# A change to a kernel

A Trainium2 kernel in raw Bass. Each change is traced through the code before it is run; then its result is given, and at the end why.

## The inputs

The reference program's inputs, by name, type and shape:

~~~text
dense_ctx: float32 [512, 16]
ids: int32 [512, 39]
tbl_0: float32 [1000, 64]
tbl_1: float32 [12500, 64]
tbl_2: float32 [125000, 64]
tbl_3: float32 [12500, 64]
tbl_4: float32 [1000, 64]
tbl_5: float32 [12500, 64]
tbl_6: float32 [125000, 64]
tbl_7: float32 [1250, 64]
tbl_8: float32 [125000, 64]
tbl_9: float32 [1250, 64]
tbl_10: float32 [12500, 64]
tbl_11: float32 [1250, 64]
tbl_12: float32 [1250, 64]
tbl_13: float32 [1000, 64]
tbl_14: float32 [12500, 64]
tbl_15: float32 [1250, 64]
tbl_16: float32 [1000, 64]
tbl_17: float32 [1250, 64]
tbl_18: float32 [12500, 64]
tbl_19: float32 [1000, 64]
tbl_20: float32 [1000, 64]
tbl_21: float32 [1250, 64]
tbl_22: float32 [1250, 64]
tbl_23: float32 [1250, 64]
tbl_24: float32 [1250, 64]
tbl_25: float32 [12500, 64]
tbl_26: float32 [1250, 64]
tbl_27: float32 [1250, 64]
tbl_28: float32 [1250, 64]
tbl_29: float32 [1250, 64]
tbl_30: float32 [1250, 64]
tbl_31: float32 [1250, 64]
tbl_32: float32 [1250, 64]
tbl_33: float32 [1250, 64]
tbl_34: float32 [1000, 64]
tbl_35: float32 [1000, 64]
tbl_36: float32 [1000, 64]
tbl_37: float32 [1000, 64]
tbl_38: float32 [1250, 64]
W_top1: float32 [757, 512]
b_top1: float32 [512]
W_top2: float32 [512, 256]
b_top2: float32 [256]
W_top3: float32 [256, 1]
~~~

## The kernel

This version passes the check below.

~~~python
from contextlib import ExitStack
import numpy as np
import concourse.bass as bass
from concourse import mybir
P = 128
B = 512
D = 64
FIELDS = 39
DENSE = 16
PARTS = 3
SMALL_ROWS = 1280
CMAX = SMALL_ROWS // P
N1, N2 = 512, 256
NB1, NB2 = N1 // P, N2 // P
TILES = B // P
GROUP = 4
QUAD = 32
HALF = B // 2
assert PARTS * CMAX <= QUAD
RANGES = [(0, 256), (256, 384), (384, 512)]
SNAP_AFTER = [3, 5, 6, 7]
FOLD = ()
FOLDED = 8
def plan(rows):
    small = sorted((f for f in range(FIELDS) if rows[f] <= SMALL_ROWS), key=lambda f: (-rows[f], f))
    big = [f for f in range(FIELDS) if rows[f] > SMALL_ROWS]
    cols = [-(-rows[f] // P) for f in small]
    groups = []
    at = 0
    while at < len(small):
        n = 1
        while n < GROUP and at + n < len(small) and cols[at + n] == cols[at]:
            n += 1
        groups.append((at, n, cols[at]))
        at += n
    ns, nb = len(small), len(big)
    known = []
    for i in range(ns):
        g = next(g for g, (f0, n, _) in enumerate(groups) if i < f0 + n)
        known.append(next(s for s, last in enumerate(SNAP_AFTER) if g <= last))
    ss = [(("s", i), ("s", j)) for j in range(ns) for i in range(j)]
    sb = [(("s", i), ("b", j)) for i in range(ns) for j in range(nb)]
    bb = [(("b", i), ("b", j)) for j in range(nb) for i in range(j)]
    half = len(SNAP_AFTER) // 2
    def stage(pair):
        return max(known[x[1]] for x in pair if x[0] == "s")
    pairs = [p for p in ss if stage(p) < half] + bb + [p for p in sb if stage(p) < half]
    for s in range(half, len(SNAP_AFTER)):
        pairs += [p for p in ss + sb if stage(p) == s]
    sizes = [sum(1 for p in ss if stage(p) == 0), P, P, P, P]
    sizes.append(len(pairs) - sum(sizes))
    assert max(sizes[:-1]) <= P and sizes[-1] + DENSE <= P
    chunks, at = [], 0
    for n in sizes:
        chunks.append(pairs[at:at + n])
        at += n
    needs = [max(stage(p) for p in chunk if p[0][0] == "s") for chunk in chunks]
    return small, big, cols, groups, chunks, needs
def selectors(chunks, ns, nb):
    use = []
    for c, chunk in enumerate(chunks):
        for side in (0, 1):
            for kind in "sb":
                if any(pair[side][0] == kind for pair in chunk):
                    use.append((c, side, kind))
    return use
def build(nc, rows, idx_big, ids_small, tables, big_tables, dense, w1, w2, vectors, ident_c, group_c, add_c,
          select_c, out):
    f32, bf16, i32 = mybir.dt.float32, mybir.dt.bfloat16, mybir.dt.int32
    ALU = mybir.AluOpType
    ACT = mybir.ActivationFunctionType
    AX = mybir.AxisListType
    small, big, cols, groups, chunks, needs = plan(rows)
    NS, NBIG, NG, NCH = len(small), len(big), len(groups), len(chunks)
    KS, KB = PARTS * NS, PARTS * NBIG
    col0 = [sum(cols[:f]) for f in range(NS + 1)]
    uses = selectors(chunks, NS, NBIG)
    early = [c for c in range(NCH) if all(b[0] == "s" for _, b in chunks[c])]
    late = [c for c in range(NCH) if c not in early]
    picks = [(c, 0, B) for c in early] + [(c, a, b) for a, b in RANGES for c in late]
    E, L = len(early), len(late)
    assert max(b - a for a, b in RANGES) <= HALF and max(FOLD, default=0) <= SNAP_AFTER[0]
    assert len(early) == 2 and len(late) == 4 and len(SNAP_AFTER) == 4 and SNAP_AFTER[-1] == NG - 1
    NP5 = len(chunks[-1])
    V_P, V_C, V_B1, V_B2, V_W3 = 0, 1, 2, 2 + NB1, 2 + NB1 + NB2
    with ExitStack() as ctx:
        def sb(name, shape, dt):
            return ctx.enter_context(nc.sbuf_tensor(name, shape, dt))
        def sem(name):
            return ctx.enter_context(nc.semaphore(name))
        table = sb("table", [P, col0[NS] * D], f32)
        row_sum = sb("row_sum", [P, col0[NS]], f32)
        rest = sb("rest", [P, 2, GROUP * CMAX], f32)
        parts = sb("parts", [P, NS, QUAD], bf16)
        ids_s = sb("ids_s", [P, B], i32)
        row_i = sb("row_i", [P, B], i32)
        col_i = sb("col_i", [P, B], i32)
        row_b = sb("row_b", [P, B], bf16)
        col_b = sb("col_b", [P, B], bf16)
        row_all = sb("row_all", [P, 2, GROUP, B], bf16)
        col_all = sb("col_all", [P, 2, B], bf16)
        onehot = sb("onehot", [P, NS, B], bf16)
        col_mask = sb("col_mask", [P, NG, B], bf16)
        masked = sb("masked", [P, 2, B], bf16)
        stack_s = sb("stack_s", [KS, len(SNAP_AFTER), B], bf16)
        idx = sb("idx", [P, TILES * NBIG], i32)
        rows_b = sb("rows_b", [P, TILES, NBIG, D], f32)
        sum_b = sb("sum_b", [P, TILES, NBIG], f32)
        rest_b = sb("rest_b", [P, TILES, NBIG], f32)
        parts_b = sb("parts_b", [P, TILES, PARTS, NBIG], bf16)
        stack_b = sb("stack_b", [KB, B], bf16)
        factor = sb("factor", [P, 2, B], f32)
        z = sb("z", [P, NCH, B], f32)
        w1_s = sb("w1_s", [P, NCH, N1], f32)
        w2_s = sb("w2_s", [P, NB1, N2], f32)
        vec = sb("vec", [P, V_W3 + NB2], f32)
        ident = sb("ident", [P, P], bf16)
        group_rows = sb("group_rows", [NS, NG * P], bf16)
        add_cols = sb("add_cols", [P, NG * KS], bf16)
        select = sb("select", [KS, len(uses) * P], bf16)
        ident_f = sb("ident_f", [P, P], f32)
        h1 = sb("h1", [P, NB1, B], f32)
        h2 = sb("h2", [P, NB2, B], f32)
        y = sb("y", [1, B], f32)
        bank = [ctx.enter_context(nc.psum_tensor(f"bank{i}", [P, 2, B], f32)) for i in range(2)]
        low = [bank[0][:, 0, :], bank[0][:, 1, :], bank[1][:, 0, :], bank[1][:, 1, :]]
        high = [ctx.enter_context(nc.psum_tensor(f"bank{i}", [P, B], f32)) for i in range(4, 8)]
        PICK, STACK = high[0], high[2]
        SEL_A, SEL_B = high[1], high[3]
        SEL = (SEL_A, SEL_B)
        sel_b = [x[:, :].rearrange("p (s c n) -> p s c n", s=2, c=2) for x in (SEL_A, SEL_B)]
        def adder(g):
            return add_cols[:, g * KS:(g + 1) * KS]
        def selector(c, side, kind, m):
            u = uses.index((c, side, kind))
            return select[0:KS if kind == "s" else KB, u * P:u * P + m]
        ids_in, idx_in, ident_in, vec_in, group_in = (
            sem("ids_in"), sem("idx_in"), sem("ident_in"), sem("vec_in"), sem("group_in"))
        add_in, select_in, dense_in, w2_in = sem("add_in"), sem("select_in"), sem("dense_in"), sem("w2_in")
        w1_in = [sem(f"w1_in{c}") for c in range(NCH)]
        ident_made = sem("ident_made")
        table_in = [sem(f"table_in{g}") for g in range(NG)]
        gathered = [sem(f"gathered{t}") for t in range(TILES)]
        out_written = sem("out_written")
        parts_zeroed = sem("parts_zeroed")
        ids_cut, ids_cut_b = sem("ids_cut"), sem("ids_cut_b")
        row_spread, row_copied = sem("row_spread"), sem("row_copied")
        col_spread, col_copied = sem("col_spread"), sem("col_copied")
        onehot_made, mask_made = sem("onehot_made"), sem("mask_made")
        rows_summed, high_made, rest_made, mid_made, parts_made = (
            sem("rows_summed"), sem("high_made"), sem("rest_made"), sem("mid_made"), sem("parts_made"))
        folded = sem("folded")
        picked, masked_made, stacked, snapped = sem("picked"), sem("masked_made"), sem("stacked"), sem("snapped")
        big_summed, big_high, big_rest, big_mid, big_parts = (
            sem("big_summed"), sem("big_high"), sem("big_rest"), sem("big_mid"), sem("big_parts"))
        big_turned, big_stacked = sem("big_turned"), sem("big_stacked")
        selected, factor_copied, z_made = sem("selected"), sem("factor_copied"), sem("z_made")
        l1_done, h1_made, l2_done, h2_made, l3_done, y_made = (
            sem("l1_done"), sem("h1_made"), sem("l2_done"), sem("h2_made"), sem("l3_done"), sem("y_made"))
        block = ctx.enter_context(nc.Block())
        def factors(k):
            c, a, b = picks[k]
            if b - a > HALF:
                return SEL_A[:, 0:b - a], SEL_B[:, 0:b - a]
            return SEL[k % 2][:, 0:b - a], SEL[k % 2][:, HALF:HALF + b - a]
        @block.sync
        def _(sp):
            def load_table(g):
                f0, n, c = groups[g]
                for f in range(f0, f0 + n):
                    for h in range(2):
                        a, b = (col0[f] + h * c // 2) * D, (col0[f] + (h + 1) * c // 2) * D
                        sp.dma_start(table[:, a:b], tables[:, a:b]).then_inc(table_in[g], 16)
            def load_w1(c):
                sp.dma_start(w1_s[:, c, :], w1[:, c, :]).then_inc(w1_in[c], 16)
            sp.dma_start(ids_s[:, :], ids_small).then_inc(ids_in, 16)
            sp.dma_start(vec[:, :], vectors).then_inc(vec_in, 16)
            load_table(0)
            sp.dma_start(add_cols[:, :], add_c).then_inc(add_in, 16)
            for g in range(1, NG):
                load_table(g)
                if g == 2:
                    sp.dma_start(select[:, :], select_c).then_inc(select_in, 16)
                if g == 3:
                    load_w1(0)
                if g == 5:
                    load_w1(1)
            for c in range(2, NCH):
                load_w1(c)
            sp.dma_start(z[NP5:NP5 + DENSE, NCH - 1, :], dense).then_inc(dense_in, 16)
            sp.dma_start(w2_s[:, :, :], w2).then_inc(w2_in, 16)
            sp.wait_ge(y_made, len(RANGES))
            sp.dma_start(out.rearrange("b one -> one b"), y[:, :]).then_inc(out_written, 16)
            sp.wait_ge(out_written, 16)
        @block.gpsimd
        def _(pool):
            pool.wait_ge(idx_in, 16)
            for t in range(TILES):
                for f in range(NBIG):
                    k = t * NBIG + f
                    nc.gpsimd.indirect_dma_start(
                        rows_b[:, t, f, :], None, big_tables[f],
                        bass.IndirectOffsetOnAxis(ap=idx[:, k:k + 1], axis=0)).then_inc(gathered[t], 16)
        @block.scalar
        def _(act):
            act.dma_start(idx[:, :], idx_big).then_inc(idx_in, 16)
            act.dma_start(ident[:, :], ident_c).then_inc(ident_in, 16)
            act.dma_start(group_rows[:, :], group_c).then_inc(group_in, 16)
            def copy_spread(g):
                _, n, _ = groups[g]
                if g >= 2:
                    act.wait_ge(onehot_made, g - 1)
                act.wait_ge(row_spread, g + 1)
                for h in range(2):
                    m = min(2, n - 2 * h)
                    if m > 0:
                        i = nc.scalar.copy(row_all[:, g % 2, 2 * h:2 * h + m, :], bank[h][:, 0:m, :])
                i.then_inc(row_copied, 1)
                act.wait_ge(col_spread, g + 1)
                if g >= 2:
                    act.wait_ge(mask_made, g - 1)
                q = n * QUAD
                nc.scalar.copy(col_all[0:q, g % 2, :], SEL_B[0:q, :]).then_inc(col_copied, 1)
            def snap(s):
                act.wait_ge(stacked, SNAP_AFTER[s] + 1)
                nc.scalar.copy(stack_s[:, s, :], STACK[0:KS, :]).then_inc(snapped, 1)
            def copy_factor(k):
                c, a, b = picks[k]
                m = len(chunks[c])
                act.wait_ge(selected, k + 1)
                if k >= 2:
                    act.wait_ge(z_made, k - 1)
                nc.scalar.copy(factor[0:m, k % 2, 0:b - a], factors(k)[0][0:m]).then_inc(factor_copied, 1)
            def sum_big(t):
                act.wait_ge(gathered[t], 16 * NBIG)
                for f in range(NBIG):
                    i = nc.scalar.activation(rows_b[:, t, f, :], rows_b[:, t, f, :], ACT.Copy,
                                             accum_out=sum_b[:, t, f:f + 1])
                i.then_inc(big_summed, 1)
            def copy_turned(r):
                a, b = RANGES[r]
                act.wait_ge(big_turned, r + 1)
                nc.scalar.copy(stack_b[:, a:b], factors(E + r * L)[0][0:KB]).then_inc(big_stacked, 1)
            def relu1(r):
                a, b = RANGES[r]
                for n in range(NB1):
                    act.wait_ge(l1_done, r * NB1 + n + 1)
                    nc.scalar.activation(h1[:, n, a:b], low[n][:, a:b], ACT.Relu,
                                         bias=vec[:, V_B1 + n:V_B1 + n + 1]).then_inc(h1_made, 1)
            def relu2(r):
                a, b = RANGES[r]
                for m in range(NB2):
                    act.wait_ge(l2_done, r * NB2 + m + 1)
                    nc.scalar.activation(h2[:, m, a:b], (PICK, STACK)[m][:, a:b], ACT.Relu,
                                         bias=vec[:, V_B2 + m:V_B2 + m + 1]).then_inc(h2_made, 1)
            def copy_y(r):
                a, b = RANGES[r]
                act.wait_ge(l3_done, r + 1)
                nc.scalar.copy(y[:, a:b], PICK[0:1, a:b]).then_inc(y_made, 1)
            copy_spread(0)
            act.wait_ge(ident_in, 16)
            nc.scalar.copy(ident_f[:, :], ident[:, :]).then_inc(ident_made, 1)
            for g in range(1, 6):
                copy_spread(g)
            act.wait_ge(vec_in, 16)
            sum_big(0)
            copy_spread(6)
            snap(0)
            copy_spread(7)
            sum_big(1)
            copy_factor(0)
            snap(1)
            copy_factor(1)
            copy_turned(0)
            copy_factor(2)
            snap(2)
            copy_factor(3)
            snap(3)
            copy_factor(4)
            copy_factor(5)
            sum_big(2)
            copy_turned(1)
            relu1(0)
            copy_factor(6)
            copy_factor(7)
            relu2(0)
            copy_factor(8)
            copy_factor(9)
            copy_y(0)
            copy_turned(2)
            relu1(1)
            copy_factor(10)
            copy_factor(11)
            relu2(1)
            copy_factor(12)
            copy_factor(13)
            copy_y(1)
            relu1(2)
            relu2(2)
            copy_y(2)
        @block.vector
        def _(dve):
            nc.vector.memset(parts[:, :, :], 0.0).then_inc(parts_zeroed, 1)
            dve.wait_ge(ids_in, 16)
            nc.vector.tensor_single_scalar(row_i[:, :], ids_s[:, :], P - 1, ALU.bitwise_and).then_inc(ids_cut, 1)
            nc.vector.tensor_single_scalar(col_i[:, :], ids_s[:, :], 7, ALU.logical_shift_right).then_inc(ids_cut, 1)
            dve.wait_ge(ids_cut, 1)
            nc.vector.tensor_copy(row_b[:, :], row_i[:, :]).then_inc(ids_cut_b, 1)
            dve.wait_ge(ids_cut, 2)
            nc.vector.tensor_copy(col_b[:, :], col_i[:, :]).then_inc(ids_cut_b, 1)
            dve.wait_ge(vec_in, 16)
            def make_onehot(g):
                f0, n, _ = groups[g]
                dve.wait_ge(row_copied, g + 1)
                nc.vector.tensor_scalar(onehot[:, f0:f0 + n, :], row_all[:, g % 2, 0:n, :], vec[:, V_P:V_P + 1],
                                        None, ALU.is_equal).then_inc(onehot_made, 1)
            def make_mask(g):
                q = groups[g][1] * QUAD
                dve.wait_ge(col_copied, g + 1)
                nc.vector.tensor_scalar(col_mask[0:q, g, :], col_all[0:q, g % 2, :], vec[0:q, V_C:V_C + 1],
                                        None, ALU.is_equal).then_inc(mask_made, 1)
            def sum_rows(g):
                f0, n, c = groups[g]
                a, b = col0[f0], col0[f0 + n]
                if g in FOLD:
                    dve.wait_ge(folded, FOLD.index(g) + 1)
                    src = SEL_A[:, 0:(b - a) * FOLDED].rearrange("p (r e) -> p r e", e=FOLDED)
                else:
                    dve.wait_ge(table_in[g], 32 * n)
                    src = table[:, a * D:b * D].rearrange("p (r d) -> p r d", d=D)
                nc.vector.tensor_reduce(row_sum[:, a:b], src, AX.X, ALU.add).then_inc(rows_summed, 1)
            def split_sums(g, step):
                f0, n, c = groups[g]
                s = row_sum[:, col0[f0]:col0[f0 + n]].rearrange("p (f c) -> p f c", c=c)
                part = [parts[:, f0:f0 + n, k * CMAX:k * CMAX + c] for k in range(PARTS)]
                r = rest[:, g % 2, 0:n * c].rearrange("p (f c) -> p f c", c=c)
                if step == 0:
                    dve.wait_ge(rows_summed, g + 1)
                    if g == 0:
                        dve.wait_ge(parts_zeroed, 1)
                    nc.vector.tensor_copy(part[0], s).then_inc(high_made, 1)
                elif step == 1:
                    dve.wait_ge(high_made, g + 1)
                    nc.vector.tensor_tensor(r, s, part[0], ALU.subtract).then_inc(rest_made, 1)
                elif step == 2:
                    dve.wait_ge(rest_made, g + 1)
                    nc.vector.tensor_copy(part[1], r).then_inc(mid_made, 1)
                else:
                    dve.wait_ge(mid_made, g + 1)
                    nc.vector.tensor_tensor(part[2], r, part[1], ALU.subtract).then_inc(parts_made, 1)
            def mask_picked(g):
                q = groups[g][1] * QUAD
                dve.wait_ge(mask_made, g + 1)
                dve.wait_ge(picked, g + 1)
                if g >= 2:
                    dve.wait_ge(stacked, g - 1)
                nc.vector.tensor_tensor(masked[0:q, g % 2, :], PICK[0:q, :], col_mask[0:q, g, :],
                                        ALU.mult).then_inc(masked_made, 1)
            def multiply(k):
                c, a, b = picks[k]
                m = len(chunks[c])
                dve.wait_ge(factor_copied, k + 1)
                nc.vector.tensor_tensor(z[0:m, c, a:b], factor[0:m, k % 2, 0:b - a], factors(k)[1][0:m],
                                        ALU.mult).then_inc(z_made, 1)
            def sum_big(t):
                dve.wait_ge(gathered[t], 16 * NBIG)
                nc.vector.tensor_reduce(sum_b[:, t, :], rows_b[:, t, :, :], AX.X, ALU.add).then_inc(big_summed, 1)
            def split_big(r):
                a, b = (x // P for x in RANGES[r])
                s = sum_b[:, a:b, :]
                dve.wait_ge(big_summed, b)
                nc.vector.tensor_copy(parts_b[:, a:b, 0, :], s).then_inc(big_high, 1)
                dve.wait_ge(big_high, r + 1)
                nc.vector.tensor_tensor(rest_b[:, a:b, :], s, parts_b[:, a:b, 0, :], ALU.subtract).then_inc(big_rest, 1)
                dve.wait_ge(big_rest, r + 1)
                nc.vector.tensor_copy(parts_b[:, a:b, 1, :], rest_b[:, a:b, :]).then_inc(big_mid, 1)
                dve.wait_ge(big_mid, r + 1)
                nc.vector.tensor_tensor(parts_b[:, a:b, 2, :], rest_b[:, a:b, :], parts_b[:, a:b, 1, :],
                                        ALU.subtract).then_inc(big_parts, 1)
            make_onehot(0)
            make_mask(0)
            make_onehot(1)
            make_mask(1)
            for g in range(NG):
                sum_rows(g)
                if g == 6:
                    multiply(0)
                if g == 7:
                    split_big(0)
                split_sums(g, 0)
                if g >= 1:
                    mask_picked(g - 1)
                split_sums(g, 1)
                if g + 2 < NG:
                    make_onehot(g + 2)
                split_sums(g, 2)
                if g + 2 < NG:
                    make_mask(g + 2)
                if g == 7:
                    multiply(1)
                split_sums(g, 3)
            mask_picked(NG - 1)
            for k in range(2, 6):
                multiply(k)
            split_big(1)
            for k in range(6, 10):
                multiply(k)
            sum_big(TILES - 1)
            split_big(2)
            for k in range(10, 14):
                multiply(k)
        @block.tensor
        def _(pe):
            def spread(g):
                f0, n, _ = groups[g]
                if g >= 1:
                    pe.wait_ge(row_copied, g)
                for j in range(n):
                    q = slice(j * QUAD, (j + 1) * QUAD)
                    k = j * QUAD + f0 + j
                    i = nc.tensor.matmul(low[j], ident[q, k:k + 1].broadcast_to([QUAD, P]), row_b[q, :],
                                         start=True, stop=True)
                i.then_inc(row_spread, 1)
                if g == 0:
                    pe.wait_ge(group_in, 16)
                if g >= 1:
                    pe.wait_ge(col_copied, g)
                i = nc.tensor.matmul(SEL_B[0:n * QUAD, :], group_rows[:, g * P:g * P + n * QUAD],
                                     col_b[0:NS, :], start=True, stop=True)
                i.then_inc(col_spread, 1)
            def fold(g):
                f0, n, _ = groups[g]
                a, b = col0[f0], col0[f0 + n]
                pe.wait_ge(table_in[g], 32 * n)
                if g == FOLD[0]:
                    pe.wait_ge(ident_made, 1)
                else:
                    pe.wait_ge(rows_summed, FOLD[FOLD.index(g) - 1] + 1)
                src = table[:, a * D:b * D].rearrange("p (r q e) -> p r q e", q=D // FOLDED, e=FOLDED)
                for q in range(D // FOLDED):
                    i = nc.tensor.matmul(SEL_A[:, 0:(b - a) * FOLDED], ident_f[:, :], src[:, :, q, :],
                                         start=q == 0, stop=q == D // FOLDED - 1)
                i.then_inc(folded, 1)
            def pick(g):
                f0, n, _ = groups[g]
                pe.wait_ge(onehot_made, g + 1)
                pe.wait_ge(parts_made, g + 1)
                if g >= 1:
                    pe.wait_ge(masked_made, g)
                for j in range(n):
                    i = nc.tensor.matmul(PICK[j * QUAD:(j + 1) * QUAD, :], parts[:, f0 + j, :], onehot[:, f0 + j, :],
                                         start=True, stop=True)
                i.then_inc(picked, 1)
            def stack(g):
                q = groups[g][1] * QUAD
                if g == 0:
                    pe.wait_ge(add_in, 16)
                pe.wait_ge(masked_made, g + 1)
                done = sum(1 for last in SNAP_AFTER if last < g)
                if done:
                    pe.wait_ge(snapped, done)
                nc.tensor.matmul(STACK[0:KS, :], adder(g)[0:q, :], masked[0:q, g % 2, :],
                                 start=g == 0, stop=g == NG - 1, skip_group_check=True).then_inc(stacked, 1)
            def free_banks(k):
                if k == 0:
                    pe.wait_ge(col_copied, NG)
                    if FOLD:
                        pe.wait_ge(rows_summed, FOLD[-1] + 1)
                elif k <= E:
                    pe.wait_ge(z_made, k)
                else:
                    pe.wait_ge(z_made, k - 1)
            def select_pairs(k):
                c, a, b = picks[k]
                m, s = len(chunks[c]), needs[c]
                pe.wait_ge(snapped, s + 1)
                if k == 0:
                    pe.wait_ge(select_in, 16)
                if k >= E:
                    pe.wait_ge(big_stacked, (k - E) // L + 1)
                free_banks(k)
                for side, to in enumerate(factors(k)):
                    mine = [kind for kind in "sb" if (c, side, kind) in uses]
                    for kind in mine:
                        src = stack_s[:, s, a:b] if kind == "s" else stack_b[:, a:b]
                        i = nc.tensor.matmul(to[0:m], selector(c, side, kind, m), src,
                                             start=kind == mine[0], stop=kind == mine[-1])
                i.then_inc(selected, 1)
            def turn_big(r):
                a, b = RANGES[r]
                pe.wait_ge(big_parts, r + 1)
                free_banks(E + r * L)
                to = factors(E + r * L)[0]
                for t in range(a // P, b // P):
                    i = nc.tensor.matmul(to[0:KB, t * P - a:(t + 1) * P - a], parts_b[:, t, :, :], ident[:, :],
                                         start=True, stop=True)
                i.then_inc(big_turned, 1)
            def layer1(k):
                c, a, b = picks[k]
                if k == 0:
                    pe.wait_ge(row_copied, NG)
                if c == NCH - 1:
                    pe.wait_ge(dense_in, 16)
                pe.wait_ge(w1_in[c], 16)
                pe.wait_ge(z_made, k + 1)
                rows_c = len(chunks[c]) + (DENSE if c == NCH - 1 else 0)
                for n in range(NB1):
                    if k > E and (k - E) % L == 0:
                        pe.wait_ge(h1_made, ((k - E) // L - 1) * NB1 + n + 1)
                    w = nc.tensor.matmul(low[n][:, a:b], w1_s[0:rows_c, c, n * P:(n + 1) * P], z[0:rows_c, c, a:b],
                                         start=c == 0, stop=c == NCH - 1, skip_group_check=True)
                    if c == NCH - 1:
                        w.then_inc(l1_done, 1)
            def layer2(r):
                a, b = RANGES[r]
                if r == 0:
                    pe.wait_ge(w2_in, 16)
                else:
                    pe.wait_ge(y_made, r)
                for m in range(NB2):
                    for n in range(NB1):
                        pe.wait_ge(h1_made, r * NB1 + n + 1)
                        w = nc.tensor.matmul((PICK, STACK)[m][:, a:b], w2_s[:, n, m * P:(m + 1) * P], h1[:, n, a:b],
                                             start=n == 0, stop=n == NB1 - 1)
                    w.then_inc(l2_done, 1)
            def layer3(r):
                a, b = RANGES[r]
                for m in range(NB2):
                    pe.wait_ge(h2_made, (r + 1) * NB2)
                    w = nc.tensor.matmul(PICK[0:1, a:b], vec[:, V_W3 + m:V_W3 + m + 1], h2[:, m, a:b],
                                         start=m == 0, stop=m == NB2 - 1)
                w.then_inc(l3_done, 1)
            pe.wait_ge(ident_in, 16)
            pe.wait_ge(ids_cut_b, 2)
            spread(0)
            spread(1)
            spread(2)
            pick(0)
            spread(3)
            stack(0)
            pick(1)
            spread(4)
            stack(1)
            pick(2)
            spread(5)
            stack(2)
            pick(3)
            spread(6)
            stack(3)
            pick(4)
            spread(7)
            stack(4)
            pick(5)
            select_pairs(0)
            stack(5)
            pick(6)
            layer1(0)
            select_pairs(1)
            stack(6)
            pick(7)
            turn_big(0)
            layer1(1)
            select_pairs(2)
            select_pairs(3)
            stack(7)
            layer1(2)
            layer1(3)
            select_pairs(4)
            select_pairs(5)
            layer1(4)
            turn_big(1)
            layer1(5)
            select_pairs(6)
            select_pairs(7)
            layer2(0)
            layer1(6)
            select_pairs(8)
            layer1(7)
            select_pairs(9)
            layer3(0)
            layer1(8)
            turn_big(2)
            layer1(9)
            select_pairs(10)
            select_pairs(11)
            layer2(1)
            layer1(10)
            select_pairs(12)
            layer1(11)
            select_pairs(13)
            layer3(1)
            layer1(12)
            layer1(13)
            layer2(2)
            layer3(2)
def kernel(**inputs):
    import ml_dtypes
    import concourse.bacc as bacc
    from concourse.bass_utils import run_bass_kernel_spmd
    x = {k: np.asarray(v) for k, v in inputs.items()}
    tbl = [x[f"tbl_{f}"] for f in range(FIELDS)]
    rows = [t.shape[0] for t in tbl]
    small, big, cols, groups, chunks, _ = plan(rows)
    NS, NBIG = len(small), len(big)
    KS, KB = PARTS * NS, PARTS * NBIG
    padded = []
    for f, c in zip(small, cols):
        t = np.concatenate([tbl[f], np.zeros((c * P - rows[f], D), tbl[f].dtype)])
        padded.append(t.reshape(c, P, D).transpose(1, 0, 2).reshape(P, c * D))
    tables = np.concatenate(padded, axis=1)
    ids = x["ids"]
    ids_small = np.zeros((P // QUAD, QUAD, B), ids.dtype)
    ids_small[:, :NS] = ids[:, small].T
    ids_small = ids_small.reshape(P, B)
    idx_big = np.ascontiguousarray(ids[:, big].reshape(TILES, P, NBIG).transpose(1, 0, 2).reshape(P, TILES * NBIG))
    upper = {pair: k for k, pair in enumerate(zip(*np.triu_indices(FIELDS, k=1)))}
    field = {("s", i): f for i, f in enumerate(small)}
    field.update({("b", i): f for i, f in enumerate(big)})
    W = x["W_top1"]
    w1 = np.zeros((P, len(chunks), N1), W.dtype)
    for c, chunk in enumerate(chunks):
        at = [upper[tuple(sorted((field[a], field[b])))] for a, b in chunk]
        w1[:len(at), c] = W[at]
    w1[len(chunks[-1]):len(chunks[-1]) + DENSE, -1] = W[W.shape[0] - DENSE:]
    w2 = np.ascontiguousarray(x["W_top2"].reshape(NB1, P, N2).transpose(1, 0, 2))
    slot = np.arange(P) % QUAD
    column = np.where(slot < PARTS * CMAX, slot % CMAX, -1)
    vectors = np.concatenate([
        np.arange(P, dtype=np.float32)[:, None], column.astype(np.float32)[:, None],
        x["b_top1"].reshape(NB1, P).T, x["b_top2"].reshape(NB2, P).T, x["W_top3"].reshape(NB2, P).T], axis=1)
    ident = np.eye(P, dtype=ml_dtypes.bfloat16)
    group_rows = np.zeros((NS, len(groups) * P), ml_dtypes.bfloat16)
    for g, (f0, n, _) in enumerate(groups):
        for j in range(n):
            group_rows[f0 + j, g * P + j * QUAD:g * P + (j + 1) * QUAD] = 1
    uses = selectors(chunks, NS, NBIG)
    add_cols = np.zeros((P, len(groups) * KS), ml_dtypes.bfloat16)
    for g, (f0, n, _) in enumerate(groups):
        for j in range(n):
            for q in range(PARTS * CMAX):
                add_cols[j * QUAD + q, g * KS + q // CMAX * NS + f0 + j] = 1
    select = np.zeros((KS, len(uses) * P), ml_dtypes.bfloat16)
    for u, (c, side, kind) in enumerate(uses):
        for m, pair in enumerate(chunks[c]):
            if pair[side][0] == kind:
                for k in range(PARTS):
                    select[k * (NS if kind == "s" else NBIG) + pair[side][1], u * P + m] = 1
    nc = bacc.Bacc("TRN2", target_bir_lowering=False, num_devices=1)
    arrays = {
        "idx_big": idx_big, "ids_small": ids_small, "small_tables": tables,
        "dense": np.ascontiguousarray(x["dense_ctx"].T), "w1": w1, "w2": w2, "vectors": vectors,
        "ident": ident, "group_rows": group_rows, "add_cols": add_cols, "select": select,
    }
    for f in big:
        arrays[f"big_table_{f}"] = tbl[f]
    ap = {n: nc.dram_tensor("in_" + n, a.shape, mybir.dt.from_np(a.dtype), kind="ExternalInput").ap() for n, a in arrays.items()}
    out = nc.dram_tensor("y_out", (B, 1), mybir.dt.float32, kind="ExternalOutput").ap()
    build(nc, rows, ap["idx_big"], ap["ids_small"], ap["small_tables"], [ap[f"big_table_{f}"] for f in big],
          ap["dense"], ap["w1"], ap["w2"], ap["vectors"], ap["ident"], ap["group_rows"], ap["add_cols"], ap["select"], out)
    r = run_bass_kernel_spmd(nc, [{"in_" + n: a for n, a in arrays.items()}], core_ids=[0])
    return r.results[0]["y_out"]
~~~

## The check

Each version is built for the chip and then run in the instruction-level simulator with its race detector on. The run must end, and the outputs must be finite and agree with the reference within bounds. A version can fail by a data race, a semaphore race, a deadlock, NaN or inf, wrong values, a read of memory that it has not written, or a refusal by the build. The simulator fills memory that was never written with NaN and refuses most reads of bytes that still belong to an earlier tile.

## Change 1, to the kernel above

~~~diff
--- before.py
+++ after.py
@@ -18,9 +18,13 @@
 HALF = B // 2
 assert PARTS * CMAX <= QUAD
 RANGES = [(0, 256), (256, 384), (384, 512)]
+FINISH = [(0, 384), (384, 512)]
 SNAP_AFTER = [3, 5, 6, 7]
+PICKS = [(0, 0, 256), (0, 256, 512), (1, 0, 256), (2, 0, 256), (2, 256, 512), (3, 0, 256), (1, 256, 384), (3, 256, 384),
+         (4, 0, 256), (4, 256, 384), (1, 384, 512), (3, 384, 512), (4, 384, 512), (5, 0, 256), (5, 256, 384), (5, 384, 512)]
 FOLD = ()
 FOLDED = 8
+TURN_BEFORE = 6
 def plan(rows):
     small = sorted((f for f in range(FIELDS) if rows[f] <= SMALL_ROWS), key=lambda f: (-rows[f], f))
     big = [f for f in range(FIELDS) if rows[f] > SMALL_ROWS]
@@ -41,19 +45,15 @@
     ss = [(("s", i), ("s", j)) for j in range(ns) for i in range(j)]
     sb = [(("s", i), ("b", j)) for i in range(ns) for j in range(nb)]
     bb = [(("b", i), ("b", j)) for j in range(nb) for i in range(j)]
-    half = len(SNAP_AFTER) // 2
     def stage(pair):
         return max(known[x[1]] for x in pair if x[0] == "s")
-    pairs = [p for p in ss if stage(p) < half] + bb + [p for p in sb if stage(p) < half]
-    for s in range(half, len(SNAP_AFTER)):
-        pairs += [p for p in ss + sb if stage(p) == s]
-    sizes = [sum(1 for p in ss if stage(p) == 0), P, P, P, P]
-    sizes.append(len(pairs) - sum(sizes))
-    assert max(sizes[:-1]) <= P and sizes[-1] + DENSE <= P
-    chunks, at = [], 0
-    for n in sizes:
-        chunks.append(pairs[at:at + n])
-        at += n
+    def of(pairs, s):
+        return [p for p in pairs if stage(p) == s]
+    first, second = of(ss, 0), of(ss, 1)
+    assert len(first) <= P <= len(second)
+    rest = bb + of(sb, 0) + second[P:] + of(sb, 1) + of(ss, 2) + of(sb, 2) + of(ss, 3) + of(sb, 3)
+    chunks = [first, rest[:P], second[:P], rest[P:2 * P], rest[2 * P:3 * P], rest[3 * P:]]
+    assert len(chunks[-1]) + DENSE <= P
     needs = [max(stage(p) for p in chunk if p[0][0] == "s") for chunk in chunks]
     return small, big, cols, groups, chunks, needs
 def selectors(chunks, ns, nb):
@@ -75,12 +75,9 @@
     KS, KB = PARTS * NS, PARTS * NBIG
     col0 = [sum(cols[:f]) for f in range(NS + 1)]
     uses = selectors(chunks, NS, NBIG)
-    early = [c for c in range(NCH) if all(b[0] == "s" for _, b in chunks[c])]
-    late = [c for c in range(NCH) if c not in early]
-    picks = [(c, 0, B) for c in early] + [(c, a, b) for a, b in RANGES for c in late]
-    E, L = len(early), len(late)
-    assert max(b - a for a, b in RANGES) <= HALF and max(FOLD, default=0) <= SNAP_AFTER[0]
-    assert len(early) == 2 and len(late) == 4 and len(SNAP_AFTER) == 4 and SNAP_AFTER[-1] == NG - 1
+    with_big = [any(b[0] == "b" for _, b in chunk) for chunk in chunks]
+    assert all(b - a <= HALF for _, a, b in PICKS) and max(FOLD, default=0) <= SNAP_AFTER[0]
+    assert len(SNAP_AFTER) == 4 and SNAP_AFTER[-1] == NG - 1
     NP5 = len(chunks[-1])
     V_P, V_C, V_B1, V_B2, V_W3 = 0, 1, 2, 2 + NB1, 2 + NB1 + NB2
     with ExitStack() as ctx:
@@ -159,9 +156,7 @@
             sem("l1_done"), sem("h1_made"), sem("l2_done"), sem("h2_made"), sem("l3_done"), sem("y_made"))
         block = ctx.enter_context(nc.Block())
         def factors(k):
-            c, a, b = picks[k]
-            if b - a > HALF:
-                return SEL_A[:, 0:b - a], SEL_B[:, 0:b - a]
+            _, a, b = PICKS[k]
             return SEL[k % 2][:, 0:b - a], SEL[k % 2][:, HALF:HALF + b - a]
         @block.sync
         def _(sp):
@@ -189,7 +184,7 @@
                 load_w1(c)
             sp.dma_start(z[NP5:NP5 + DENSE, NCH - 1, :], dense).then_inc(dense_in, 16)
             sp.dma_start(w2_s[:, :, :], w2).then_inc(w2_in, 16)
-            sp.wait_ge(y_made, len(RANGES))
+            sp.wait_ge(y_made, len(FINISH))
             sp.dma_start(out.rearrange("b one -> one b"), y[:, :]).then_inc(out_written, 16)
             sp.wait_ge(out_written, 16)
         @block.gpsimd
@@ -210,12 +205,12 @@
                 _, n, _ = groups[g]
                 if g >= 2:
                     act.wait_ge(onehot_made, g - 1)
-                act.wait_ge(row_spread, g + 1)
                 for h in range(2):
                     m = min(2, n - 2 * h)
                     if m > 0:
+                        act.wait_ge(row_spread, 2 * g + h + 1)
                         i = nc.scalar.copy(row_all[:, g % 2, 2 * h:2 * h + m, :], bank[h][:, 0:m, :])
-                i.then_inc(row_copied, 1)
+                        i.then_inc(row_copied, 1 if n > 2 else 2)
                 act.wait_ge(col_spread, g + 1)
                 if g >= 2:
                     act.wait_ge(mask_made, g - 1)
@@ -225,7 +220,7 @@
                 act.wait_ge(stacked, SNAP_AFTER[s] + 1)
                 nc.scalar.copy(stack_s[:, s, :], STACK[0:KS, :]).then_inc(snapped, 1)
             def copy_factor(k):
-                c, a, b = picks[k]
+                c, a, b = PICKS[k]
                 m = len(chunks[c])
                 act.wait_ge(selected, k + 1)
                 if k >= 2:
@@ -240,64 +235,54 @@
             def copy_turned(r):
                 a, b = RANGES[r]
                 act.wait_ge(big_turned, r + 1)
-                nc.scalar.copy(stack_b[:, a:b], factors(E + r * L)[0][0:KB]).then_inc(big_stacked, 1)
+                nc.scalar.copy(stack_b[:, a:b], PICK[0:KB, a:b]).then_inc(big_stacked, 1)
             def relu1(r):
-                a, b = RANGES[r]
+                a, b = FINISH[r]
                 for n in range(NB1):
                     act.wait_ge(l1_done, r * NB1 + n + 1)
                     nc.scalar.activation(h1[:, n, a:b], low[n][:, a:b], ACT.Relu,
                                          bias=vec[:, V_B1 + n:V_B1 + n + 1]).then_inc(h1_made, 1)
             def relu2(r):
-                a, b = RANGES[r]
+                a, b = FINISH[r]
                 for m in range(NB2):
                     act.wait_ge(l2_done, r * NB2 + m + 1)
                     nc.scalar.activation(h2[:, m, a:b], (PICK, STACK)[m][:, a:b], ACT.Relu,
                                          bias=vec[:, V_B2 + m:V_B2 + m + 1]).then_inc(h2_made, 1)
             def copy_y(r):
-                a, b = RANGES[r]
+                a, b = FINISH[r]
                 act.wait_ge(l3_done, r + 1)
                 nc.scalar.copy(y[:, a:b], PICK[0:1, a:b]).then_inc(y_made, 1)
-            copy_spread(0)
-            act.wait_ge(ident_in, 16)
-            nc.scalar.copy(ident_f[:, :], ident[:, :]).then_inc(ident_made, 1)
-            for g in range(1, 6):
+            for g in range(5):
                 copy_spread(g)
-            act.wait_ge(vec_in, 16)
             sum_big(0)
+            copy_spread(5)
             copy_spread(6)
+            sum_big(1)
             snap(0)
             copy_spread(7)
-            sum_big(1)
             copy_factor(0)
+            copy_factor(1)
             snap(1)
-            copy_factor(1)
             copy_turned(0)
             copy_factor(2)
+            sum_big(2)
             snap(2)
             copy_factor(3)
-            snap(3)
             copy_factor(4)
             copy_factor(5)
-            sum_big(2)
+            snap(3)
             copy_turned(1)
+            for k in range(6, 10):
+                copy_factor(k)
+            copy_turned(2)
+            for k in range(10, 16):
+                copy_factor(k)
             relu1(0)
-            copy_factor(6)
-            copy_factor(7)
             relu2(0)
-            copy_factor(8)
-            copy_factor(9)
+            relu1(1)
             copy_y(0)
-            copy_turned(2)
-            relu1(1)
-            copy_factor(10)
-            copy_factor(11)
             relu2(1)
-            copy_factor(12)
-            copy_factor(13)
             copy_y(1)
-            relu1(2)
-            relu2(2)
-            copy_y(2)
         @block.vector
         def _(dve):
             nc.vector.memset(parts[:, :, :], 0.0).then_inc(parts_zeroed, 1)
@@ -311,7 +296,7 @@
             dve.wait_ge(vec_in, 16)
             def make_onehot(g):
                 f0, n, _ = groups[g]
-                dve.wait_ge(row_copied, g + 1)
+                dve.wait_ge(row_copied, 2 * g + 2)
                 nc.vector.tensor_scalar(onehot[:, f0:f0 + n, :], row_all[:, g % 2, 0:n, :], vec[:, V_P:V_P + 1],
                                         None, ALU.is_equal).then_inc(onehot_made, 1)
             def make_mask(g):
@@ -357,7 +342,7 @@
                 nc.vector.tensor_tensor(masked[0:q, g % 2, :], PICK[0:q, :], col_mask[0:q, g, :],
                                         ALU.mult).then_inc(masked_made, 1)
             def multiply(k):
-                c, a, b = picks[k]
+                c, a, b = PICKS[k]
                 m = len(chunks[c])
                 dve.wait_ge(factor_copied, k + 1)
                 nc.vector.tensor_tensor(z[0:m, c, a:b], factor[0:m, k % 2, 0:b - a], factors(k)[1][0:m],
@@ -377,50 +362,50 @@
                 dve.wait_ge(big_mid, r + 1)
                 nc.vector.tensor_tensor(parts_b[:, a:b, 2, :], rest_b[:, a:b, :], parts_b[:, a:b, 1, :],
                                         ALU.subtract).then_inc(big_parts, 1)
+            onehots = {0: [1, 2], 1: [3], 2: [4], 3: [5], 4: [6], 5: [7]}
             make_onehot(0)
             make_mask(0)
-            make_onehot(1)
-            make_mask(1)
             for g in range(NG):
                 sum_rows(g)
                 if g == 6:
-                    multiply(0)
-                if g == 7:
-                    split_big(0)
+                    multiply(1)
                 split_sums(g, 0)
                 if g >= 1:
                     mask_picked(g - 1)
                 split_sums(g, 1)
-                if g + 2 < NG:
-                    make_onehot(g + 2)
+                for h in onehots.get(g, []):
+                    make_onehot(h)
+                    make_mask(h)
+                if g == 5:
+                    multiply(0)
+                    split_big(0)
                 split_sums(g, 2)
-                if g + 2 < NG:
-                    make_mask(g + 2)
                 if g == 7:
-                    multiply(1)
+                    multiply(2)
                 split_sums(g, 3)
+            multiply(3)
             mask_picked(NG - 1)
-            for k in range(2, 6):
-                multiply(k)
+            multiply(4)
             split_big(1)
-            for k in range(6, 10):
+            for k in range(5, 8):
                 multiply(k)
             sum_big(TILES - 1)
             split_big(2)
-            for k in range(10, 14):
+            for k in range(8, 16):
                 multiply(k)
         @block.tensor
         def _(pe):
             def spread(g):
                 f0, n, _ = groups[g]
-                if g >= 1:
-                    pe.wait_ge(row_copied, g)
                 for j in range(n):
                     q = slice(j * QUAD, (j + 1) * QUAD)
                     k = j * QUAD + f0 + j
+                    if g >= 1 and j % 2 == 0:
+                        pe.wait_ge(row_copied, 2 * g - 1 + j // 2)
                     i = nc.tensor.matmul(low[j], ident[q, k:k + 1].broadcast_to([QUAD, P]), row_b[q, :],
                                          start=True, stop=True)
-                i.then_inc(row_spread, 1)
+                    if j % 2 == 1 or j == n - 1:
+                        i.then_inc(row_spread, 1 if n > 2 else 2)
                 if g == 0:
                     pe.wait_ge(group_in, 16)
                 if g >= 1:
@@ -447,6 +432,8 @@
                 pe.wait_ge(parts_made, g + 1)
                 if g >= 1:
                     pe.wait_ge(masked_made, g)
+                if g == TURN_BEFORE:
+                    pe.wait_ge(big_stacked, 1)
                 for j in range(n):
                     i = nc.tensor.matmul(PICK[j * QUAD:(j + 1) * QUAD, :], parts[:, f0 + j, :], onehot[:, f0 + j, :],
                                          start=True, stop=True)
@@ -461,24 +448,20 @@
                     pe.wait_ge(snapped, done)
                 nc.tensor.matmul(STACK[0:KS, :], adder(g)[0:q, :], masked[0:q, g % 2, :],
                                  start=g == 0, stop=g == NG - 1, skip_group_check=True).then_inc(stacked, 1)
-            def free_banks(k):
+            def select_pairs(k):
+                c, a, b = PICKS[k]
+                m, s = len(chunks[c]), needs[c]
+                pe.wait_ge(snapped, s + 1)
+                if with_big[c]:
+                    pe.wait_ge(big_stacked, sum(1 for _, end in RANGES if end <= b))
                 if k == 0:
-                    pe.wait_ge(col_copied, NG)
+                    pe.wait_ge(select_in, 16)
                     if FOLD:
                         pe.wait_ge(rows_summed, FOLD[-1] + 1)
-                elif k <= E:
-                    pe.wait_ge(z_made, k)
+                elif k == 1:
+                    pe.wait_ge(col_copied, NG)
                 else:
                     pe.wait_ge(z_made, k - 1)
-            def select_pairs(k):
-                c, a, b = picks[k]
-                m, s = len(chunks[c]), needs[c]
-                pe.wait_ge(snapped, s + 1)
-                if k == 0:
-                    pe.wait_ge(select_in, 16)
-                if k >= E:
-                    pe.wait_ge(big_stacked, (k - E) // L + 1)
-                free_banks(k)
                 for side, to in enumerate(factors(k)):
                     mine = [kind for kind in "sb" if (c, side, kind) in uses]
                     for kind in mine:
@@ -489,42 +472,44 @@
             def turn_big(r):
                 a, b = RANGES[r]
                 pe.wait_ge(big_parts, r + 1)
-                free_banks(E + r * L)
-                to = factors(E + r * L)[0]
+                pe.wait_ge(masked_made, TURN_BEFORE if r == 0 else NG)
                 for t in range(a // P, b // P):
-                    i = nc.tensor.matmul(to[0:KB, t * P - a:(t + 1) * P - a], parts_b[:, t, :, :], ident[:, :],
+                    i = nc.tensor.matmul(PICK[0:KB, t * P:(t + 1) * P], parts_b[:, t, :, :], ident[:, :],
                                          start=True, stop=True)
                 i.then_inc(big_turned, 1)
             def layer1(k):
-                c, a, b = picks[k]
+                c, a, b = PICKS[k]
                 if k == 0:
-                    pe.wait_ge(row_copied, NG)
+                    pe.wait_ge(row_copied, 2 * NG)
                 if c == NCH - 1:
                     pe.wait_ge(dense_in, 16)
                 pe.wait_ge(w1_in[c], 16)
                 pe.wait_ge(z_made, k + 1)
                 rows_c = len(chunks[c]) + (DENSE if c == NCH - 1 else 0)
+                done = sum(1 for _, end in FINISH if end <= a)
                 for n in range(NB1):
-                    if k > E and (k - E) % L == 0:
-                        pe.wait_ge(h1_made, ((k - E) // L - 1) * NB1 + n + 1)
+                    if done and c == NCH - 1:
+                        pe.wait_ge(h1_made, (done - 1) * NB1 + n + 1)
                     w = nc.tensor.matmul(low[n][:, a:b], w1_s[0:rows_c, c, n * P:(n + 1) * P], z[0:rows_c, c, a:b],
-                                         start=c == 0, stop=c == NCH - 1, skip_group_check=True)
-                    if c == NCH - 1:
+                                         start=k == 0, stop=c == NCH - 1, skip_group_check=True)
+                    if c == NCH - 1 and b in [end for _, end in FINISH]:
                         w.then_inc(l1_done, 1)
-            def layer2(r):
-                a, b = RANGES[r]
-                if r == 0:
+            def layer2(r, m):
+                a, b = FINISH[r]
+                if r == 0 and m == 0:
                     pe.wait_ge(w2_in, 16)
-                else:
+                    pe.wait_ge(big_stacked, len(RANGES))
+                if r > 0 and m == 0:
                     pe.wait_ge(y_made, r)
-                for m in range(NB2):
-                    for n in range(NB1):
-                        pe.wait_ge(h1_made, r * NB1 + n + 1)
-                        w = nc.tensor.matmul((PICK, STACK)[m][:, a:b], w2_s[:, n, m * P:(m + 1) * P], h1[:, n, a:b],
-                                             start=n == 0, stop=n == NB1 - 1)
-                    w.then_inc(l2_done, 1)
+                if r > 0 and m == 1:
+                    pe.wait_ge(h2_made, r * NB2)
+                for n in range(NB1):
+                    pe.wait_ge(h1_made, r * NB1 + n + 1)
+                    w = nc.tensor.matmul((PICK, STACK)[m][:, a:b], w2_s[:, n, m * P:(m + 1) * P], h1[:, n, a:b],
+                                         start=n == 0, stop=n == NB1 - 1)
+                w.then_inc(l2_done, 1)
             def layer3(r):
-                a, b = RANGES[r]
+                a, b = FINISH[r]
                 for m in range(NB2):
                     pe.wait_ge(h2_made, (r + 1) * NB2)
                     w = nc.tensor.matmul(PICK[0:1, a:b], vec[:, V_W3 + m:V_W3 + m + 1], h2[:, m, a:b],
@@ -535,64 +520,46 @@
             spread(0)
             spread(1)
             spread(2)
-            pick(0)
-            spread(3)
-            stack(0)
-            pick(1)
-            spread(4)
-            stack(1)
-            pick(2)
-            spread(5)
-            stack(2)
-            pick(3)
-            spread(6)
-            stack(3)
+            for g in range(4):
+                pick(g)
+                spread(g + 3)
+                stack(g)
             pick(4)
             spread(7)
+            select_pairs(0)
             stack(4)
             pick(5)
-            select_pairs(0)
+            select_pairs(1)
             stack(5)
+            turn_big(0)
+            layer1(0)
             pick(6)
-            layer1(0)
-            select_pairs(1)
+            select_pairs(2)
+            layer1(1)
             stack(6)
+            select_pairs(3)
             pick(7)
-            turn_big(0)
-            layer1(1)
-            select_pairs(2)
-            select_pairs(3)
+            layer1(2)
+            select_pairs(4)
+            layer1(3)
             stack(7)
-            layer1(2)
-            layer1(3)
-            select_pairs(4)
             select_pairs(5)
-            layer1(4)
             turn_big(1)
-            layer1(5)
-            select_pairs(6)
-            select_pairs(7)
-            layer2(0)
-            layer1(6)
-            select_pairs(8)
-            layer1(7)
-            select_pairs(9)
+            for k in range(4, 8):
+                layer1(k)
+                select_pairs(k + 2)
+            turn_big(2)
+            for k in range(8, 14):
+                layer1(k)
+                select_pairs(k + 2)
+            layer1(14)
+            layer2(0, 0)
+            layer1(15)
+            layer2(0, 1)
             layer3(0)
-            layer1(8)
-            turn_big(2)
-            layer1(9)
-            select_pairs(10)
-            select_pairs(11)
-            layer2(1)
-            layer1(10)
-            select_pairs(12)
-            layer1(11)
-            select_pairs(13)
+            layer2(1, 0)
+            layer2(1, 1)
             layer3(1)
-            layer1(12)
-            layer1(13)
-            layer2(2)
-            layer3(2)
 def kernel(**inputs):
     import ml_dtypes
     import concourse.bacc as bacc
~~~

### Trace

1. The hunks in order.
- Constants: `FINISH`, a 16-entry `PICKS`, `TURN_BEFORE`.
- `plan`: re-cuts the pairs into six chunks.
- Asserts and `factors(k)`: always half banks of `SEL[k % 2]`.
- `sp`: waits `y_made` 2.
- `copy_spread`: `row_spread`/`row_copied` counted by half group.
- `copy_turned`: reads PICK.
- ACT order: changed, with the `ident_f` copy and the `ident_in` and `vec_in` waits dropped.
- DVE: `row_copied` wait and order.
- `spread`: waits and increments.
- `pick(6)`: waits `big_stacked`.
- `select_pairs`: absorbs `free_banks`.
- `turn_big`: writes PICK.
- `layer1`: start and `l1_done`.
- `layer2`: split by m.
- PE order.

2. Sizes. FIELDS=39 gives 741 pairs. The old asserts force 117..128 pairs at stage 0, so groups 0..3 hold 16 fields and `first` is 120. The last chunk is 741-120-512=109, and 109+16=125 fits. The old `len(early) == 2` means at least 128 stage-1 ss pairs, so `P <= len(second)` holds.
`needs`: chunk 1 takes bb and sb0. With NS=32 that is 21+112=133≥128, and a smaller NS gives more, so its need is 0. Chunk 2 needs 1.
Could chunk 3 need stage 3, which would deadlock `select_pairs(5)` against `snap(3)`, since that follows `copy_factor(5)`? Stage-3 pairs number at most 4·35+6=146. The rest through stage 2 is at least 741-146-248=347≥256, so its need is at most 2.

3. Half-group counts. `i.then_inc(row_spread, 1 if n > 2 else 2)` fires at j=1 and the last j for n=3,4, and once by 2 for n≤2, so 2 per group. `row_copied` is likewise 2 per group.
Copy h waits 2g+h+1: g=0 waits 1 and 2; g=7 waits 15.
Spread j=0 waits 2g-1 (the previous bank[0] copy) and j=2 waits 2g. `low[0:2]` lie in bank[0] and `low[2:4]` in bank[1], so PE never writes a bank that ACT still reads.
`make_onehot` waits 2g+2, both halves. `row_all` reuse still waits `onehot_made` g-1 before both copies.
Is a compute increment of 2 legal? The Trainium skill's overview says that compute semaphores increment by 1. Groups 0..3 have n=4 and groups 4,5 sum to at least 7, so only groups 6 and 7 could use 2. This stays a small doubt.

4. Dropped waits. `ident_f` is read only by `fold`, and FOLD is empty. `relu1` reads `vec` on ACT without its own `vec_in`, but DVE waits `vec_in` before `make_onehot(0)` and ACT waits `onehot_made`, so the order is carried through.

5. SEL banks. k=0 writes SEL_A, which had no earlier user. k=1 writes SEL_B after `col_copied` 8. k≥2 waits `z_made` k-1, so `multiply(k-2)` has left that bank. `multiply(k)` waits `factor_copied` k+1, so ACT and DVE do not read one bank together. The second side's start clears bits, not data, and the first side is already finished. `factor` slot k%2 waits `z_made` k-1. DVE issues multiplies 0,1,2,3,4,5..7,8..15, so the counts name the right ones.

6. PICK shared with `turn_big`. `turn_big(0)` waits `masked_made` 6, after `mask_picked(5)`. `pick(6)` then waits `big_stacked` 1, so ACT has read the turned rows. `turn_big(1)` waits `masked_made` 8. `turn_big(2)` follows `select_pairs(6)`, which waited `big_stacked` 2. `layer2(0, 0)` waits 3. Each output is complete in one start/stop matmul.
For big chunks, b=256,384,512 give `big_stacked` 1,2,3. The 256:512 picks use chunks 0 and 2, which hold no big field.

7. Early deadlock walk. DVE at g=0 makes onehots 1 and 2. They need spreads 1 and 2, which PE issues before `pick(0)`. For g≥1 onehot g+2 needs `spread(g+2)`, issued after `pick(g-1)`, whose parts exist.
At g=5 onehot 7 needs `copy_spread(7)`. ACT reaches it after `snap(0)` (`stacked` 4, before `pick(4)`), and PE issues `spread(7)` right after `pick(4)`. `multiply(0)` needs `select_pairs(0)`, before `stack(4)`. `split_big(0)` needs `big_summed` 2 from two ACT sums, already issued. Only then is `parts_made` 6, which `pick(5)` wants.
At g=6 `multiply(1)` needs `select_pairs(1)`, issued before `stack(5)`, whose wait on `masked_made` 6 follows `multiply(1)`. Closed.

8. Later walk. `snap(1)` needs `stacked` 6; then `copy_turned(0)` needs `turn_big(0)`, right after `stack(5)` and before `pick(6)`. `select_pairs(2)` waits `z_made` 1. `multiply(2)` at g=7 gates `parts_made` 8, and pick 2 is selected before `pick(7)`.
ACT `snap(2)` needs `stack(6)`, issued before `select_pairs(3)`. `multiply(3)` needs factor 4, and `layer1(3)` stands before `stack(7)`; `multiply(3)` precedes `mask_picked(7)`, so no cycle. `select_pairs(4)` is before `layer1(3)`.
`turn_big(1)` needs `split_big(1)`, after `multiply(4)`, whose factor comes before `snap(3)`. `select_pairs(6)` needs `copy_turned(1)`, behind `snap(3)` (`stack(7)`, done). `turn_big(2)` needs `multiply(7)`; `copy_turned(2)` follows factor 9, selected before the turn. `select_pairs(10)` can go. The last, `select_pairs(15)`, waits `z_made` 14.

9. STACK snapshots. `stack(4)`, `stack(6)` and `stack(7)` wait `snapped` 1, 2 and 3. `layer2(0, 1)` comes after `select_pairs(8)`. Chunk 4 starts no later than stage 3 and its wait is `needs`+1, so is `snapped` 4 really reached? `layer1` of its picks does not show it, but stage-3 pairs exceed chunk 5's 109 places: with y fields in group 7 there are y(39-y)+y(y-1)/2. For y=4 that is 146, so chunk 4 needs 3. For y≤2 at most 75, and chunk 4 may need only 2.

10. Correction to step 9: chunk 5 always holds the tail of stage 3, so `select_pairs(13)` waits `snapped` 4 before `layer2`. STACK is free whatever y is.

11. Layer 1 bits. Only k=0 starts. By the Trainium skill's PSUM page, `first_mm` clears bits over the whole 2 KiB bank and later matmuls overwrite where a bit is clear. So k=1 (256:512) overwrites stale spread data, and every later chunk adds. Each column range meets chunks 0..5 once, with 5 last. `layer1(0)` waits `row_copied` 16.
`l1_done` rises at k=14 (b=384) and k=15 (b=512), not at k=13. That gives 4 and 8, as `relu1` expects. MATMULs complete in program order, so k=13 is covered. k=15 waits `h1_made` n+1 before writing a bank that `relu1(0)` reads; k=10..12 precede k=14.

12. Tail. `layer2(0, 0)` writes PICK while `relu1` has finished with `h1`. `layer2(0, 1)` writes STACK while ACT reads PICK. `layer3(0)` waits `h2_made` 2. `layer2(1, 0)` waits `y_made` 1; ACT's preceding `relu1(1)` needs only k=15. `layer2(1, 1)` waits `h2_made` 2. `layer3(1)` waits 4. Final `y_made` is 2, matching `sp`.

13. Weighing. No fault is established. The riskiest new access is `turn_big(0)` in PICK between `pick(5)` and `pick(6)`, closed by `pe.wait_ge(masked_made, TURN_BEFORE if r == 0 else NG)` and `pe.wait_ge(big_stacked, 1)`. The remaining doubt is the increment of 2. The forecast is a pass.

Verdict before the run: it passes the check (chance of passing: 88 in 100).

### Result

The version passed the check.

## Why change 1 passed

A near version deadlocked:

~~~text
DeadlockException: Deadlock detected!
simulate(): machine quiescent with 10 timeline(s) still parked — deadlock:
  Core 0: DVE waits for ACT, ACT waits for PE, PE waits for DVE.
  Core 0: DVE is stuck at I-577 (TensorTensor, kernel.py:348): factor_copied (Sem156) is 2 and must be >= 3. ACT I-345 (TensorCopy, kernel.py:228) would add 1, but comes 1 instruction after I-344, where ACT is stuck; 13 more instructions would add to it.
  Core 0: ACT is stuck at I-344 (EventSemaphore, just before kernel.py:228): selected (Sem155) is 2 and must be >= 3. PE I-793 (Matmult, kernel.py:470) would add 1, but comes 8 instructions after I-783, where PE is stuck; 13 more instructions would add to it.
[cut]
~~~

From that version to this one:

~~~diff
--- before.py
+++ after.py
@@ -380,12 +380,11 @@
                     multiply(0)
                     split_big(0)
-                if g == 6:
-                    multiply(2)
                 split_sums(g, 2)
                 if g == 7:
-                    multiply(3)
+                    multiply(2)
                 split_sums(g, 3)
+            multiply(3)
+            mask_picked(NG - 1)
             multiply(4)
-            mask_picked(NG - 1)
             split_big(1)
             for k in range(5, 8):
@@ -493,5 +492,5 @@
                         pe.wait_ge(h1_made, (done - 1) * NB1 + n + 1)
                     w = nc.tensor.matmul(low[n][:, a:b], w1_s[0:rows_c, c, n * P:(n + 1) * P], z[0:rows_c, c, a:b],
-                                         start=c == 0, stop=c == NCH - 1, skip_group_check=True)
+                                         start=k == 0, stop=c == NCH - 1, skip_group_check=True)
                     if c == NCH - 1 and b in [end for _, end in FINISH]:
                         w.then_inc(l1_done, 1)
~~~

The easiest break was the place of `multiply(2)` in the DVE stream. It needs `factor_copied` 3, hence `selected` 3 from `select_pairs(2)`, which PE issues after `pick(6)`. `pick(6)` waits `parts_made` 7, given by `split_sums(6, 3)`.

The near version ran `multiply(2)` at g == 6, before that step. Its message shows DVE with `factor_copied` at 2, needing 3, and ACT with `selected` at 2, needing 3. PE is stuck at I-783, likely the `parts_made` wait of `pick(6)`, since the message does not name it. DVE could never reach the increment that frees PE.

Here `if g == 7:` with `multiply(2)` comes after `parts_made` 7. `pe` issues `select_pairs(2)` before `pick(7)`, so nothing circles. `multiply(3)` follows `split_sums(7, 3)`; `select_pairs(3)` also precedes `pick(7)`.

The near version also had `start=c == 0`. Picks 0 and 1 both use chunk 0, so the second start would clear the whole bank's bits and pick 2 would overwrite the sum in columns 0:256. `start=k == 0` prevents that. This second fault was not run; its rule is on the Trainium skill's PSUM page. The deadlock rule comes from the code and the message.

On a chip. No chip run of this version is shown, and a pass in the simulator leaves that open.

The trace in hindsight. The forecast was right. Step 8 decided it: "pick 2 is selected before `pick(7)`", while `multiply(2)` gates only `parts_made` 8. Step 11 closed the start flag correctly.

Step 9's "stage-3 pairs exceed chunk 5's 109 places" is false for y ≤ 2 (75 at most) and true from y = 3 (111); step 10 repairs the conclusion.

Step 12's "`relu1` has finished with `h1`" is false: `layer2(0, 0)` starts at `h1_made` 1, each matmul waiting only for its own slice n, which suffices.

Step 13 ranks the PICK sharing above the DVE order that actually deadlocked nearby. The increment of 2 in step 3 is settled by the pass: by the printed table shapes group 7 has n=2, so it used the increment.

To carry over. When a consumer is moved within a hand-ordered engine stream, check that the producer it waits for is not queued behind a wait that only a later instruction of that same stream meets. When an accumulation is split by columns within a PSUM bank and quadrant and the column groups are open at once, check that only the first matmul in that bank and quadrant carries the start flag.
